# A change to a kernel

A Trainium2 kernel in raw Bass. Each change is traced through the code before it is run; then its result is given, and at the end why.

## The inputs

From the reference program:

~~~python
kernel_name = 'mk_xattn_ffn_d2_seqx_r8_2a8dde'
~~~

The reference program's inputs, by name, type and shape:

~~~text
x: float32 [2, 512, 128]
ctx_1024: float32 [2, 154, 128]
mask_BxS2_bk0: bool [2, 154]
L0_xattn_Wq: float32 [128, 128]
L0_xattn_bq: float32 [128]
L0_xattn_Wk: float32 [128, 128]
L0_xattn_bk: float32 [128]
L0_xattn_Wv: float32 [128, 128]
L0_xattn_bv: float32 [128]
L0_xattn_Wo: float32 [128, 128]
L0_xattn_bo: float32 [128]
L0_xattn_gamma: float32 [128]
L0_xattn_beta: float32 [128]
L0_ffn_wf: float32 [128, 128]
L0_ffn_uf: float32 [128, 128]
L0_ffn_bf: float32 [128]
L0_ffn_wi: float32 [128, 128]
L0_ffn_ui: float32 [128, 128]
L0_ffn_bi: float32 [128]
L0_ffn_wc: float32 [128, 128]
L0_ffn_uc: float32 [128, 128]
L0_ffn_bc: float32 [128]
L0_ffn_wo: float32 [128, 128]
L0_ffn_uo: float32 [128, 128]
L0_ffn_bo: float32 [128]
L0_ffn_in_c: float32 [128]
L1_xattn_Wq: float32 [128, 128]
L1_xattn_bq: float32 [128]
L1_xattn_Wkv: float32 [128, 256]
L1_xattn_bkv: float32 [256]
L1_xattn_Wo: float32 [128, 128]
L1_xattn_bo: float32 [128]
L1_ffn_Wg: float32 [128, 8]
L1_ffn_bg: float32 [8]
L1_ffn_W1: float32 [8, 128, 256]
L1_ffn_b1: float32 [8, 256]
L1_ffn_W2: float32 [8, 256, 128]
L1_ffn_b2: float32 [8, 128]
~~~

## The kernel

This version passes the check below. Parts that the changes do not touch are left out, as marked.

~~~python
from contextlib import ExitStack
import concourse.bass as bass
from concourse import mybir
P = 128
NB = 2
NJ = 4
T = NJ * P
TK = 154
KB = 32
TKP = P + KB
KR = TK - P
H = 16
HD = P // H
HG = 4
HQ = H // HG
GW = 32
HALVES = ((0, 9), (9, 7))
E = 8
HC = 2
BP = 64
EPS_LN = 1e-5
EPS_DEN = 1e-6
MASKED = -3e38
QK_SCALE = float(HD) ** -0.5
SLOTS = ((0, 0), (0, 1), (1, 0), (1, 1), (0, 2), (2, 0))
ROW_MASK = len(SLOTS) * HD
ROW_MAX = ROW_MASK + 1
ROWS_SCORE = ROW_MASK + 1
ROWS_ALL = ROW_MAX + 3
F32 = mybir.dt.float32
F32R = mybir.dt.float32r
BF16 = mybir.dt.bfloat16
U8 = mybir.dt.uint8
U32 = mybir.dt.uint32
ALU = mybir.AluOpType
ACT = mybir.ActivationFunctionType
AX = mybir.AxisListType
W_FFN = ("wf", "wi", "wc", "uf", "ui", "uc", "wo", "uo")
C_BQ0, C_BF, C_BI, C_BC, C_INC, C_BOF, C_BK1, C_BQ1, C_B1 = 0, 1, 2, 3, 4, 5, 6, 7, 8
N_COLS = C_B1 + E * HC
R_BO0, R_GAMMA, R_BETA, R_BO1, R_BG = 0, P, 2 * P, 3 * P, 4 * P
R_BK0, R_BV0, R_BV1 = R_BG + E, R_BG + E + P, R_BG + E + 2 * P
N_ROWS = R_BV1 + P
LN_X, LN_R, LN_X1, LN_X2, LN_X3 = range(5)
N_LN = 5
NJ_DVE = 2
T_NORM0, T_NORM1, T_NORM2, T_NORM3, T_TURN, T_PROJ, T_IN, T_GATE, T_PICK, T_COMB, T_NEXT = range(11)
UNIT_PE = {1: (0, T_NORM0), 3: (0, T_NORM1), 4: (0, T_NORM2), 5: (0, T_NORM3), 7: (0, T_TURN), 9: (0, T_PROJ),
           11: (1, T_NORM0), 13: (0, T_IN), 15: (0, T_GATE), 17: (0, T_COMB), 18: (1, T_NORM1), 21: (1, T_NORM2)}
UNIT_ACT = {8: (0, T_PROJ), 13: (0, T_IN), 15: (0, T_GATE), 18: (0, T_COMB)}
UNIT_DVE = {1: (0, T_NORM0), 3: (0, T_NORM1), 4: (0, T_NORM2), 5: (0, T_NORM3), 9: (0, T_PROJ), 11: (1, T_NORM0),
            12: (0, T_IN), 15: (0, T_GATE), 16: (0, T_PICK), 18: (1, T_NORM1), 21: (1, T_NORM2)}
TAIL_PE = {(0, 1): T_TURN, (0, 3): T_PROJ, (3, 0): T_IN, (3, 2): T_GATE, (5, 2): T_COMB}
TAIL_ACT = {(0, 1): T_PROJ, (2, 2): T_NEXT, (3, 0): T_IN, (4, 0): T_GATE, (5, 2): T_COMB}
TAIL_DVE = {(0, 3): T_PROJ, (2, 2): T_IN, (3, 3): T_GATE, (4, 2): T_PICK}
LN_X3_UNIT = 10
LAG = 4
def two_blocks(nc, x, ctxt, mask, w_ctx, w_l0, w_ffn, w_l1, cols, rows, w1, w2, b2, out):
    with ExitStack() as ctx:
        def sb(name, shape, dt=F32):
            return ctx.enter_context(nc.sbuf_tensor(name, shape, dt))
        bank = [ctx.enter_context(nc.psum_tensor(f"bank{i}", [P, 512], F32)) for i in range(8)]
        def sem(name):
            return ctx.enter_context(nc.semaphore(name))
        x_t = sb("x_t", [P, NB, NJ, P])
        ctx_t = sb("ctx_t", [P, NB, TKP])
        ctx_rep = sb("ctx_rep", [P, NB, HG, KB])
        mask_u = sb("mask_u", [1, NB, TKP], U8)
        mask_b = sb("mask_b", [1, NB, TKP], BF16)
        wc_s = sb("wc_s", [P, 4 * P])
        w0_s = sb("w0_s", [P, 2 * P])
        wf_s = sb("wf_s", [P, 8 * P])
        w3_s = sb("w3_s", [P, 2 * P + E])
        col = sb("col", [P, N_COLS])
        row = sb("row", [P, N_ROWS])
        w1_s = sb("w1_s", [P, E, HC * P])
        w2_s = w1_s[:].rearrange("p e (c d) -> p e c d", c=HC)
        w1_h = sb("w1_h", [P, E, HC * P], F32R)
        w1_l = sb("w1_l", [P, E, HC * P], F32R)
        w2_h = sb("w2_h", [P, E, HC, P], F32R)
        w2_l = sb("w2_l", [P, E, HC, P], F32R)
        b2_s = sb("b2_s", [3 * E, P])
        b2_r = sb("b2_r", [3 * E, P])
        b2_part = sb("b2_part", [3 * E, 3, P], BF16)
        pick_e = sb("pick_e", [3 * E, E, P], BF16)
        ident = sb("ident", [P, P])
        ident_b = sb("ident_b", [P, P], BF16)
        ones_b = sb("ones_b", [3, T], BF16)
        exp_warm = sb("exp_warm", [1, 1])
        m_half = sb("m_half", [P, NJ])
        iota_u = sb("iota_u", [P, E], U32)
        iota_f = sb("iota_f", [P, E])
        bq0_1 = sb("bq0_1", [P, 1])
        bq0_neg = sb("bq0_neg", [P, 1])
        gate0 = sb("gate0", [P, 3])
        gate1 = sb("gate1", [P, 3])
        c0_half = sb("c0_half", [P, 1])
        eps_den = sb("eps_den", [P, 1])
        v_done = sb("v_done", [1, 1])
        o_done = sb("o_done", [1, 1])
        stats = sb("stats", [P, N_LN, NB, NJ, 6])
        mv = sb("mv", [P, N_LN, NB, NJ, 2])
        vare = sb("vare", [P, N_LN, NB, NJ])
        rstd = sb("rstd", [P, N_LN, NB, NJ])
        neg_mean = sb("neg_mean", [P, N_LN, NB, NJ])
        mean_rstd = sb("mean_rstd", [P, N_LN, NB, NJ])
        k0 = sb("k0", [P, NB, 2, P])
        k0_b = sb("k0_b", [P, NB, 2, P])
        k0_m = sb("k0_m", [P, NB, 2, P])
        k0_e = sb("k0_e", [P, NB, 2, P])
        v0 = sb("v0", [P, NB, 2, P + 1])
        kv0 = sb("kv0", [P, NB, P + 1])
        a_n = sb("a_n", [P, NB, NJ, P])
        y_t = sb("y_t", [P, NB, NJ, P])
        x_beta = sb("x_beta", [P, NB, NJ, P])
        a_f = sb("a_f", [P, NB, T])
        q_m = sb("q_m", [P, NB, T])
        q_e = sb("q_e", [P, NB, T])
        q0 = sb("q0", [P, NB, T])
        den = q_e
        rden = q_m
        r_t = sb("r_t", [P, NB, NJ, P])
        x1 = sb("x1", [P, NB, NJ, P])
        z_n = a_n
        z_f = q0
        NPR = 2 * (HG + 1)
        prob = sb("prob", [P, NPR, T])
        g_act = prob[:, 0:NB * 3].rearrange("p (b g) t -> p b g t", b=NB)
        g_f = q_m
        g_i = q_e
        u_f = g_act[:, :, 0]
        cell = y_t[:].rearrange("p b j d -> p b (j d)")
        uo_half = sb("uo_half", [P, P])
# ... lines 134 to 140 left out
        NH = 2 * HC
# ... lines 142 to 145 left out
        q_stack = sb("q_stack", [P, H, T], BF16)
        k1 = g_act[:, 0, 1, 0:NB * TKP].rearrange("p (b k) -> p b k", b=NB)
        k_r1 = g_act[:, 0, 2, 0:NB * TKP].rearrange("p (b k) -> p b k", b=NB)
        k_part = g_act[:, 1, 1].bitcast(BF16)[:, 0:NB * 3 * TKP].rearrange("p (b s k) -> p b s k", b=NB, s=3)
        k_stack = sb("k_stack", [P, H, TKP], BF16)
        v1 = k0_m
        v_a = sb("v_a", [P, NB, H, GW])
        v_b = sb("v_b", [P, NB, HQ, HG * GW])
        nmax = sb("nmax", [P, NB, NJ, H])
        nm_r1 = sb("nm_r1", [P, NB, NJ, H])
        nm_part = [sb(f"nm_part{k}", [P, NB, NJ, 3, n], BF16) for k, (_, n) in enumerate(HALVES)]
        nm_f = [sb(f"nm_f{k}", [3 * n, T], BF16) for k, (_, n) in enumerate(HALVES)]
        o_ev = ((q_m[:, 0], q_m[:, 1], q_e[:, 0], q_e[:, 1]), (a_f[:, 0], a_f[:, 1], cell[:, 0], cell[:, 1]))
        rsum = sb("rsum", [P, NB, HQ, NJ * HG])
        o_t = z_n
        o_f = z_f
        x3 = r_t
        e_n = z_n
        e_f = z_f
        NEC = 3
        ec = sb("ec", [P, NEC, T])
        ec_h = sb("ec_h", [P, NEC, T], F32R)
        ec_l = sb("ec_l", [P, NEC, T], F32R)
        logit = sb("logit", [P, NB, NJ, E])
        top_v = sb("top_v", [P, NB, NJ, E])
        top_i = sb("top_i", [P, NB, NJ, E], U32)
        top_f = sb("top_f", [P, NB, NJ, E])
        gap = sb("gap", [P, NB, NJ])
        gap_e = sb("gap_e", [P, NB, NJ])
        gap_1 = sb("gap_1", [P, NB, NJ])
        w_top = sb("w_top", [P, NB, 2, NJ])
        hit1 = sb("hit1", [P, NB, NJ, E])
        hit2 = sb("hit2", [P, NB, NJ, E])
        hit1w = sb("hit1w", [P, NB, NJ, E])
        hit2w = sb("hit2w", [P, NB, NJ, E])
        comb = sb("comb", [P, NB, NJ, E])
        comb_r = sb("comb_r", [P, NB, NJ, E])
        comb_part = sb("comb_part", [P, NB, NJ, 3, E], BF16)
        comb_f = k0[0:3 * E].rearrange("p b c d -> p (b c d)").bitcast(BF16).rearrange("p (b t) -> p b t", b=NB)
        y_f = q_m
        res = x1
        ld_x = [sem(f"ld_x{b}") for b in range(NB)]
        ld_ctx = sem("ld_ctx")
        ld_row = sem("ld_row")
        ld_col = sem("ld_col")
        ld_mask = sem("ld_mask")
        ld_b2 = sem("ld_b2")
        ld_w0 = sem("ld_w0")
        ld_wf = sem("ld_wf")
        ld_w3 = sem("ld_w3")
        ld_w1 = sem("ld_w1")
        w1_based = sem("w1_based")
        ld_b1 = sem("ld_b1")
        ld_w2 = sem("ld_w2")
        pool_step = sem("pool_step")
        consts_ready = sem("consts_ready")
        dve_step = sem("dve_step")
        eps_ready = sem("eps_ready")
        a_bo_ready = sem("a_bo_ready")
        r_ready = sem("r_ready")
        bq0_ready = sem("bq0_ready")
        v_pad = sem("v_pad")
        v_ready = sem("v_ready")
        k1_ready = sem("k1_ready")
        den_ready = sem("den_ready")
        rden_ready = sem("rden_ready")
        b2_ready = sem("b2_ready")
        pad_ready = sem("pad_ready")
        mask_ready = sem("mask_ready")
        ctx_rep_ready = sem("ctx_rep_ready")
        var_ready = sem("var_ready")
        mean_ready = sem("mean_ready")
        rstd_ready = sem("rstd_ready")
        mean_rstd_ready = sem("mean_rstd_ready")
        ctx_a_mm = sem("ctx_a_mm")
        ctx_b_mm = sem("ctx_b_mm")
        k1_mm = sem("k1_mm")
        k0_neg = sem("k0_neg")
        k0_exp = sem("k0_exp")
        k0_ready = sem("k0_ready")
        v0_ready = sem("v0_ready")
        v1_ready = sem("v1_ready")
        kv0_mm = sem("kv0_mm")
        kv0_ready = sem("kv0_ready")
        gate_c_mm = sem("gate_c_mm")
        gate_c_ready = sem("gate_c_ready")
        k_parts = sem("k_parts")
        k_stacked = [sem(f"k_stacked{b}") for b in range(NB)]
        a_ready = sem("a_ready")
        a_ready_act = sem("a_ready_act")
        a_tr = sem("a_tr")
        a_f_ready = sem("a_f_ready")
        y_ready = sem("y_ready")
        q0_mm = sem("q0_mm")
        q0_neg = sem("q0_neg")
        q0_exp = sem("q0_exp")
        q0_ready = sem("q0_ready")
        num_mm = sem("num_mm")
        u_ready = sem("u_ready")
        att0_mm = sem("att0_mm")
        x_beta_ready = sem("x_beta_ready")
        z_ready = sem("z_ready")
        z_ready_act = sem("z_ready_act")
        z_tr = sem("z_tr")
        z_f_ready = sem("z_f_ready")
# ... lines 251 to 309 left out
        UPB = H + HQ
        UNITS = [(hq, i) for hq in range(HQ) for i in range(HG + 1)]
        UNITS_ALL = NB * UPB
        RING = (0, 1, 6, 7)
        PV = (4, 5)
        TB = (2, 3)
        XP = ((4, 5), (2, 3))
        OUT = ((0, slice(0, NJ), XP[0][1]), (1, slice(0, NJ // 2), XP[1][1]), (1, slice(NJ // 2, NJ), XP[0][0]))
        GROUPS = [(b, k, j, g, min(3, h0 + n - g)) for b in range(NB) for k, (h0, n) in enumerate(HALVES)
                  for j in range(NJ) for g in range(h0, h0 + n, 3)]
        END = [[sum(v[:2] <= (b, k) for v in GROUPS) for k in range(2)] for b in range(NB)]
        ITEMS = []
        for n in range(END[0][0], len(GROUPS)):
            ITEMS.append(n)
            for b in range(NB):
                for k in range(2):
                    if n + 1 == END[b][k] + 3:
                        ITEMS.append((b, k))
        ITEMS.append((1, 1))
        ALONE = 7
        PER_UNIT = {u: 1 + (u % 2 if u < UPB else 0) for u in range(UNITS_ALL)}
        def items_after(u):
            lo = ALONE + sum(PER_UNIT[v] for v in range(u)) if u >= 0 else 0
            return range(lo, min(len(ITEMS), lo + (PER_UNIT[u] if u >= 0 else ALONE)))
        def bank_of(n):
            return RING[n % 4] if n < END[0][0] else TB[ITEMS.index(n) % 2]
        def spread_bank(n):
            return XP[1][1] if n < 2 or n >= E else XP[0][1]
        def pv_done(u):
            return u // (HG + 1) * 2 + (2 if u % (HG + 1) == HG else 1)
        block = ctx.enter_context(nc.Block())
        @block.sync
        def _(sp):
            for b in range(NB):
                sp.dma_start(x_t[:, b], x[b].rearrange("(p j) d -> p j d", j=NJ)).then_inc(ld_x[b], 16)
            sp.dma_start(row[:], rows.partition_broadcast(P)).then_inc(ld_row, 16)
            sp.dma_start(w0_s[:], w_l0).then_inc(ld_w0, 16)
            sp.dma_start(wf_s[:], w_ffn).then_inc(ld_wf, 16)
            sp.dma_start(w3_s[:], w_l1).then_inc(ld_w3, 16)
            for p in range(3):
                sp.dma_start(b2_s[p * E:(p + 1) * E], b2).then_inc(ld_b2, 16)
            sp.dma_start(w1_s[:], w1.rearrange("e d h -> d e h")).then_inc(ld_w1, 16)
            sp.dma_start(w1_first[:], w1[:, 0, :].partition_broadcast(P)).then_inc(ld_w1, 16)
            sp.wait_ge(mask_ready, 1)
            for b in range(NB):
                sp.dma_start(q_stack[BP * b + ROW_MASK:BP * b + ROW_MASK + 1],
                             ones_b[0:1, :].rearrange("p (o t) -> p o t", o=1).broadcast_to([1, H, T]))\
                  .then_inc(q_stacked[b], 16)
                sp.dma_start(k_stack[BP * b + ROW_MAX:BP * b + ROW_MAX + 3],
                             ones_b[:, 0:TKP].rearrange("p (o t) -> p o t", o=1).broadcast_to([3, H, TKP]))\
                  .then_inc(k_stacked[b], 16)
            sp.wait_ge(k_parts, 1)
            for b in range(NB):
                for s, (_, kp) in enumerate(SLOTS):
                    sp.dma_start(k_stack[BP * b + HD * s:BP * b + HD * s + HD], k_part[:, b, kp])\
                      .then_inc(k_stacked[b], 16)
                sp.dma_start(k_stack[BP * b + ROW_MASK:BP * b + ROW_MASK + 1],
                             mask_b[0:1, b:b + 1, :].broadcast_to([1, H, TKP])).then_inc(k_stacked[b], 16)
            sp.wait_ge(w1_based, 4)
            sp.dma_start(w1_s[0:1].rearrange("q e (c p) -> q (e c) p", c=HC),
                         cols[:, C_B1:C_B1 + E * HC].rearrange("p (o v) -> o v p", o=1),
                         allow_slow_non_contiguous=True).then_inc(ld_b1, 16)
            for b in range(NB):
                for part in range(3):
                    sp.wait_ge(q_parts, 3 * b + part + 1)
                    for s, (qp, _) in enumerate(SLOTS):
                        if qp == part:
                            sp.dma_start(q_stack[BP * b + HD * s:BP * b + HD * s + HD], q_part[:, b, qp])\
                              .then_inc(q_stacked[b], 16)
            for b in range(NB):
                for k, (h0, n) in enumerate(HALVES):
                    sp.wait_ge(nm_f_ready, 2 * b + k + 1)
                    sp.dma_start(q_stack[BP * b + ROW_MAX:BP * b + ROW_MAX + 3, h0:h0 + n], nm_f[k][:])\
                      .then_inc(nm_stacked[b][k], 16)
            for k, (b, tiles, _) in enumerate(OUT):
                sp.wait_ge(res_ready, k + 1)
                sp.dma_start(out[b].rearrange("(p j) d -> p j d", j=NJ)[:, tiles], res[:, b, tiles]).then_inc(stored, 16)
            sp.wait_ge(stored, 16 * len(OUT))
        @block.gpsimd
        def _(pool):
            steps = [0]
            def link(ins):
                steps[0] += 1
                ins.then_inc(pool_step, 1)
                pool.wait_ge(pool_step, steps[0])
            link(pool.memset(ident[:], 0.0))
            link(pool.affine_select(out=ident[:], in_=ident[:], compare_op=ALU.not_equal, fill=1.0,
                                    base=0, pattern=[[-1, P]], channel_multiplier=1))
            pool.memset(m_half[:], -0.5).then_inc(consts_ready, 1)
            pool.tensor_copy(ident_b[:], ident[:]).then_inc(consts_ready, 1)
            pool.iota(iota_u[:], pattern=[[1, E]], base=0, channel_multiplier=0).then_inc(consts_ready, 1)
            pool.wait_ge(consts_ready, 3)
            def rstd_of(n, b):
                k = n * NB + b
                pool.wait_ge(var_ready, k + 1)
                pool.tensor_tensor(rstd[:, n, b], vare[:, n, b], m_half[:], ALU.pow).then_inc(rstd_ready, 1)
                pool.wait_ge(rstd_ready, k + 1)
                pool.wait_ge(mean_ready, k + 1)
                pool.tensor_tensor(mean_rstd[:, n, b], neg_mean[:, n, b], rstd[:, n, b], ALU.mult)\
                    .then_inc(mean_rstd_ready, 1)
            def weight_lo(k):
                pool.wait_ge(w_hi, k + 1)
                w, h, lo = (w1_s, w1_h, w1_l) if k < 4 else (w2_s, w2_h, w2_l)
                s = slice(2 * (k % 4), 2 * (k % 4) + 2)
                pool.tensor_tensor(lo[:, s], w[:, s], h[:, s].bitcast(F32), ALU.subtract).then_inc(w_lo, 1)
            def add_rows(dst, src, off, b, done):
                v = row[:, off:off + P].rearrange("p (o d) -> p o d", o=1).broadcast_to([P, NJ, P])
                pool.tensor_tensor(dst[:, b], src[:, b], v, ALU.add).then_inc(done, 1)
            for b in range(NB):
                rstd_of(LN_X, b)
            pool.wait_ge(ld_row, 16)
            for b in range(NB):
                pool.wait_ge(ld_x[b], 16)
                add_rows(x_beta, x_t, R_BETA, b, x_beta_ready)
            pool.wait_ge(k1_ready, 1)
            link(pool.tensor_copy(k_part[:, :, 0], k1[:]))
            link(pool.tensor_tensor(k_r1[:], k1[:], k_part[:, :, 0], ALU.subtract))
# ... lines 427 to 433 left out
            for k in range(4):
                s = slice(2 * k, 2 * k + 2)
                pool.tensor_tensor(w1_s[:, s], w1_s[:, s], w1_first[:, s], ALU.subtract).then_inc(w1_based, 1)
            for b in range(NB):
                rstd_of(LN_R, b)
# ... lines 439 to 461 left out
            def rows_of(k):
                return ident[0:3 * E, k * E:(k + 1) * E].rearrange("p (e o) -> p e o", o=1)\
                    .broadcast_to([3 * E, E, P])
            link(pool.tensor_tensor(pick_e[:], rows_of(0), rows_of(1), ALU.add))
# ... lines 466 to 473 left out
            def scaled_lo(n):
                pool.wait_ge(ec_hi, n + 1)
                pool.tensor_tensor(ec_l[:, n % NEC], ec[:, n % NEC], ec_h[:, n % NEC].bitcast(F32),
                                   ALU.subtract).then_inc(ec_lo, 1)
            def one_row(b):
                pool.wait_ge(logit_mm, b + 1)
                pool.memset(e_f[0:1, b], 1.0).then_inc(e_one, 1)
# ... lines 481 to 489 left out
                scaled_lo(n + NEC)
        @block.scalar
        def _(act):
            act.dma_start(ctx_t[:, :, 0:TK], ctxt).then_inc(ld_ctx, 16)
            act.dma_start(wc_s[:], w_ctx).then_inc(ld_ctx, 16)
            act.dma_start(col[:], cols).then_inc(ld_col, 16)
            act.dma_start(mask_u[:, :, 0:TK], mask).then_inc(ld_mask, 16)
            def copy_out(src, dst, ready, n, done):
                act.wait_ge(ready, n)
                nc.scalar.activation(dst, src, ACT.Copy).then_inc(done, 1)
            def weight_hi(k):
                act.wait_ge(ld_b1 if k < 4 else ld_w2, 16)
                w, h = (w1_s, w1_h) if k < 4 else (w2_s, w2_h)
                s = slice(2 * (k % 4), 2 * (k % 4) + 2)
                nc.scalar.activation(h[:, s], w[:, s], ACT.Copy).then_inc(w_hi, 1)
            def values_out(b):
                act.wait_ge(v0_ready, b + 1)
                nc.scalar.activation(v1[:, b, 0], bank[b][:, 2 * P:3 * P], ACT.Copy)
                nc.scalar.activation(v1[:, b, 1], bank[2 + b][:, 2 * P:3 * P], ACT.Copy).then_inc(v1_ready, 1)
            def normalise(n, b, src, dst, ready, first=NJ_DVE):
                act.wait_ge(mean_rstd_ready, n * NB + b + 1)
                for j in range(first, NJ):
                    last = nc.scalar.activation(dst[:, b, j], src(b, j), ACT.Identity,
                                                bias=mean_rstd[:, n, b, j:j + 1], scale=rstd[:, n, b, j:j + 1])
                last.then_inc(ready, 1)
            def key_exp(b):
                act.wait_ge(k0_neg, b + 1)
                nc.scalar.activation(k0_e[:, b], k0_m[:, b], ACT.Exp).then_inc(k0_exp, 1)
            def query_exp(b):
                act.wait_ge(q0_mm, b + 1)
                if b == 0:
                    act.wait_ge(bq0_ready, 1)
                nc.scalar.activation(q_m[:, b], bank[6 + b][:], ACT.Relu, bias=bq0_neg[:], scale=-1.0)\
                  .then_inc(q0_neg, 1)
                act.wait_ge(q0_neg, b + 1)
                nc.scalar.activation(q_e[:, b], q_m[:, b], ACT.Exp, scale=-1.0).then_inc(q0_exp, 1)
            def denominator(b):
                act.wait_ge(kv0_ready, b + 1)
                act.wait_ge(q0_ready, b + 1)
                nc.scalar.activation(den[:, b], q0[:, b], ACT.Identity, bias=eps_den[:],
                                     scale=kv0[:, b, P:P + 1]).then_inc(den_ready, 1)
            act.wait_ge(eps_ready, 1)
            nc.scalar.activation(exp_warm[:], eps_den[0:1, :], ACT.Exp)
            for b in range(NB):
                normalise(LN_X, b, lambda b, j: x_t[:, b, j], a_n, a_ready_act)
            key_exp(0)
            copy_out(bank[6][:], a_f[:, 0], a_tr, 1, a_f_ready)
            act.wait_ge(k1_mm, 1)
            act.wait_ge(ld_col, 16)
            nc.scalar.activation(k1[:], bank[5][:, 0:NB * TKP].rearrange("p (b k) -> p b k", b=NB), ACT.Identity,
                                 bias=col[:, C_BK1:C_BK1 + 1], scale=1.0).then_inc(k1_ready, 1)
            query_exp(0)
            key_exp(1)
            copy_out(bank[7][:], a_f[:, 1], a_tr, 2, a_f_ready)
            denominator(0)
            query_exp(1)
            values_out(0)
            values_out(1)
            denominator(1)
            act.wait_ge(ld_wf, 16)
            nc.scalar.activation(uo_half[:], wf_s[:, 7 * P:8 * P], ACT.Copy, scale=0.5).then_inc(uo_ready, 1)
            for k in range(4):
                weight_hi(k)
            act.wait_ge(r_ready, 2)
            normalise(LN_R, 1, lambda b, j: y_t[:, b, j], y_t, y_ready, 0)
            for b in range(NB):
                normalise(LN_X1, b, lambda b, j: x1[:, b, j], z_n, z_ready_act)
                if b == 0:
                    copy_out(bank[6][:], z_f[:, 0], z_tr, 1, z_f_ready)
            for b in range(NB):
                act.wait_ge(k_stacked[b], 16 * (len(SLOTS) + 2))
            for step in range(NB):
                bias = gate0 if step == 0 else gate1
                for g in range(3):
                    if step == 0 and g == 2:
                        copy_out(bank[7][:], z_f[:, 1], z_tr, 2, z_f_ready)
                    act.wait_ge(gates_mm, 3 * step + g + 1)
                    nc.scalar.activation(g_act[:, step, g], bank[3 * step + g][:], ACT.Tanh,
                                         bias=bias[:, g:g + 1], scale=1.0 if g == 2 else 0.5).then_inc(gates_act, 1)
            for b in range(NB):
                act.wait_ge(h_mm, b + 1)
                nc.scalar.activation(h_f[:, b], bank[b][:], ACT.Tanh, bias=col[:, C_BOF:C_BOF + 1],
                                     scale=1.0).then_inc(h_act, 1)
            for b in range(NB):
                normalise(LN_X2, b, lambda b, j: x2[:, b, j], s_n, s_ready_act)
                copy_out(bank[2 + b][:], s_f[:, b], s_tr, b + 1, s_f_ready)
            for k in range(4, 8):
                weight_hi(k)
            def max_out(b, k):
                n = 3 * HALVES[k][1]
                if b == 1:
                    act.wait_ge(nm_stacked[0][k], 16)
                src = bank[TB[ITEMS.index((b, k)) % 2]]
                copy_out(src[0:n, 0:T // 2].bitcast(BF16), nm_f[k][:], nm_tr, 2 * b + k + 1, nm_f_ready)
            def exps(u):
                act.wait_ge(st_mm, u + 1)
                if u >= NPR:
                    act.wait_ge(pv_mm, pv_done(u - NPR))
                nc.scalar.activation(prob[:, u % NPR], bank[RING[u % 4]][:], ACT.Exp).then_inc(prob_ready, 1)
            def group_out(m):
                b, hq = divmod(m, HQ)
                act.wait_ge(pv_mm, pv_done(b * UPB + hq * (HG + 1) + HG))
                nc.scalar.activation(o_ev[b][hq], bank[PV[m % 2]][:], ACT.Copy).then_inc(o_ev_ready, 1)
            def tail(b, piece):
                first = bank[TB[0]][:]
                if piece == T_PROJ:
                    copy_out(first, o_f[:, b], o_tr, b + 1, o_f_ready)
                elif piece == T_IN:
                    copy_out(first, e_f[:, b], e_tr, b + 1, e_f_ready)
                elif piece == T_NEXT:
                    normalise(LN_X3, b, lambda b, j: x3[:, b, j], e_n, e_ready_act)
# ... lines 601 to 603 left out
                elif piece == T_COMB:
                    copy_out(bank[TB[0]][0:3 * E, 0:T // 2].bitcast(BF16), comb_f[:, b], comb_tr, b + 1,
                             comb_f_ready)
            def scaled_hi(n):
                act.wait_ge(ec_ready, n + 1)
                nc.scalar.activation(ec_h[:, n % NEC], ec[:, n % NEC], ACT.Copy).then_inc(ec_hi, 1)
            def hidden(n, c):
                g = n * HC + c
                act.wait_ge(h1_mm, g + 1)
                if g >= NH:
                    act.wait_ge(y_mm, (g - NH) // HC + 1)
                nc.scalar.activation(hid_h[:, g % NH], bank[RING[g % 4]][:], ACT.Relu).then_inc(hid_hi, 1)
            act.wait_ge(q_stacked[1], 16 * (len(SLOTS) + 1))
            for u in range(-1, UNITS_ALL + LAG + 1):
                if 0 <= u < UNITS_ALL:
                    exps(u)
                if u < UNITS_ALL:
                    for i in items_after(u):
                        if isinstance(ITEMS[i], tuple):
                            max_out(*ITEMS[i])
                m, late = divmod(u - LAG - 1, HG + 1)
                if late == HG and m >= 0:
                    group_out(m)
                if u - UPB in UNIT_ACT:
                    tail(*UNIT_ACT[u - UPB])
                if u in (UNITS_ALL, UNITS_ALL + 2):
                    scaled_hi((u - UNITS_ALL) // 2)
            for c in range(HC):
                hidden(0, c)
            scaled_hi(2)
            for n in range(NB * E):
                for i in range(HC + 1):
                    if (n, i) in TAIL_ACT:
                        tail(1, TAIL_ACT[n, i])
                    if i < HC and n + 1 < NB * E:
                        hidden(n + 1, i)
                    elif i == HC and n + NEC < NB * E:
                        scaled_hi(n + NEC)
                if n == E:
                    copy_out(bank[XP[0][0]][:], y_f[:, 0], y_mm, E, y_f_ready)
            for k, (_, tiles, _) in enumerate(OUT[1:]):
                c = slice(tiles.start * P, tiles.stop * P)
                copy_out(bank[XP[1][0]][:, c], y_f[:, 1, c], y_mm, NB * E, y_f_ready)
        @block.tensor
        def _(pe):
            def transposes(dst, src, done):
                for j in range(NJ):
                    last = pe.transpose(dst[:, j * P:(j + 1) * P], src[:, j], ident[:])
                last.then_inc(done, 1)
            pe.wait_ge(ld_ctx, 32)
            pe.wait_ge(pad_ready, 1)
            for b in range(NB):
                pe.matmul(bank[b][:, 0:3 * P], ctx_t[:, b, 0:P], wc_s[:, 0:3 * P], start=True, stop=True)\
                  .then_inc(ctx_a_mm, 1)
                if b == 0:
                    pe.wait_ge(ctx_rep_ready, 1)
                pe.matmul(bank[2 + b][:, 0:3 * P], ctx_rep[:, b], wc_s[:, 0:3 * P], start=True, stop=True)\
                  .then_inc(ctx_b_mm, 1)
            pe.wait_ge(consts_ready, 3)
            for b in range(NB):
                pe.wait_ge(a_ready, b + 1)
                pe.wait_ge(a_ready_act, b + 1)
                transposes(bank[6 + b], a_n[:, b], a_tr)
                if b == 0:
                    pe.matmul(bank[5][:, 0:NB * TKP], wc_s[:, 3 * P:4 * P], ctx_t[:], start=True, stop=True)\
                      .then_inc(k1_mm, 1)
                pe.wait_ge(ld_w0, 16)
                pe.wait_ge(a_f_ready, b + 1)
                pe.matmul(bank[6 + b][:], w0_s[:, 0:P], a_f[:, b], start=True, stop=True).then_inc(q0_mm, 1)
                pe.wait_ge(k0_ready, b + 1)
                pe.wait_ge(v0_ready, b + 1)
                if b == 1:
                    pe.wait_ge(k1_ready, 1)
                o = bank[4 + b][:, 0:P + 1]
                pe.matmul(o, k0[:, b, 0], v0[:, b, 0], start=True, stop=False)
                pe.matmul(o, k0[0:KR, b, 1], v0[0:KR, b, 1], start=False, stop=True).then_inc(kv0_mm, 1)
            def numerator(b):
                pe.wait_ge(kv0_ready, b + 1)
                pe.wait_ge(q0_ready, b + 1)
                pe.matmul(bank[6 + b][:], kv0[:, b, 0:P], q0[:, b], start=True, stop=True).then_inc(num_mm, 1)
            def project(b):
                pe.wait_ge(u_ready, b + 1)
                for j in range(NJ):
                    last = pe.matmul(bank[4 + b][:, j * P:(j + 1) * P], u_f[:, b, j * P:(j + 1) * P],
                                     w0_s[:, P:2 * P], start=True, stop=True)
                last.then_inc(att0_mm, 1)
            numerator(0)
            numerator(1)
            project(0)
            pe.wait_ge(v1_ready, NB)
            pe.wait_ge(ld_wf, 16)
            pe.wait_ge(ld_col, 16)
            for g in range(3):
                last = pe.matmul(bank[1][:, g:g + 1], wf_s[:, (3 + g) * P:(4 + g) * P], col[:, C_INC:C_INC + 1],
                                 start=True, stop=True)
            last.then_inc(gate_c_mm, 1)
            project(1)
            pe.wait_ge(gate_c_ready, 1)
            pe.wait_ge(z_ready, 1)
            pe.wait_ge(z_ready_act, 1)
            transposes(bank[6], z_n[:, 0], z_tr)
            for step in range(NB):
                pe.wait_ge(z_f_ready, step + 1)
                for g in range(3):
                    mm = pe.matmul(bank[3 * step + g][:], wf_s[:, g * P:(g + 1) * P], z_f[:, step],
                                   start=True, stop=step == 0)
                    if step == 0:
                        mm.then_inc(gates_mm, 1)
                        if g == 1:
                            pe.wait_ge(z_ready, 2)
                            pe.wait_ge(z_ready_act, 2)
                            transposes(bank[7], z_n[:, 1], z_tr)
            for b in range(NB):
                pe.wait_ge(gates_act, b + 1)
                pe.matmul(bank[b][:], wf_s[:, 6 * P:7 * P], z_f[:, b], start=True, stop=False)
            pe.wait_ge(cell_ready, 1)
            for g in range(3):
                pe.matmul(bank[3 + g][:], wf_s[:, (3 + g) * P:(4 + g) * P], cell[:, 0], start=False, stop=True)\
                  .then_inc(gates_mm, 1)
            pe.wait_ge(uo_ready, 1)
            pe.wait_ge(cell_ready, 2)
            for b in range(NB):
                pe.matmul(bank[b][:], uo_half[:], cell[:, 1], start=False, stop=True).then_inc(h_mm, 1)
            for b in range(NB):
                pe.wait_ge(h_act, b + 1)
                for j in range(NJ):
                    last = pe.transpose(bank[6 + b][:, j * P:(j + 1) * P], h_f[:, b, j * P:(j + 1) * P], ident[:])
                last.then_inc(h_tr, 1)
            pe.wait_ge(gates_act, 6)
            pe.wait_ge(ld_w3, 16)
            for b in range(NB):
# ... lines 735 to 737 left out
                pe.wait_ge(s_f_ready, b + 1)
                pe.matmul(bank[4 + b][:], w3_s[:, 0:P], s_f[:, b], start=True, stop=True).then_inc(q1_mm, 1)
            def scores(n):
                b, _, j, h0, nh = GROUPS[n]
                for i in range(nh):
                    last = pe.matmul(bank[bank_of(n)][:, i * TK:(i + 1) * TK],
                                     q_stack[BP * b:BP * b + ROWS_SCORE, h0 + i, j * P:(j + 1) * P],
                                     k_stack[BP * b:BP * b + ROWS_SCORE, h0 + i, 0:TK], start=True, stop=True)
                last.then_inc(score_mm, 1)
            def max_turn(b, k):
                pe.wait_ge(nm_parts, 2 * b + k + 1)
                nm_ps = bank[TB[ITEMS.index((b, k)) % 2]][0:3 * HALVES[k][1], 0:T // 2].bitcast(BF16)
                for j in range(NJ):
                    last = pe.transpose(nm_ps[:, j * P:(j + 1) * P], nm_part[k][:, b, j], ident_b[:])
                last.then_inc(nm_tr, 1)
# ... lines 753 to 767 left out
            def st(u):
# ... lines 769 to 778 left out
                if i < HG:
                    last = pe.matmul(o[:], k_stack[BP * b:BP * b + ROWS_ALL, hq * HG + i, 0:P],
                                     q_stack[BP * b:BP * b + ROWS_ALL, hq * HG + i], start=True, stop=True)
                else:
                    for g in range(HG):
                        last = pe.matmul(o[KB * g:KB * g + KB], k_stack[BP * b:BP * b + ROWS_ALL, hq * HG + g, P:TKP],
                                         q_stack[BP * b:BP * b + ROWS_ALL, hq * HG + g], start=True, stop=True)
                last.then_inc(st_mm, 1)
            def pv(u):
# ... lines 788 to 794 left out
                if i == HG - 1:
# ... lines 796 to 800 left out
                    for g in range(HG):
                        last = pe.matmul(o[GW * g:GW * g + GW], v_a[:, b, hq * HG + g], prob[:, (u - i + g) % NPR],
                                         start=True, stop=False)
                else:
                    last = pe.matmul(o[:], v_b[:, b, hq], prob[:, u % NPR], start=False, stop=True)
                last.then_inc(pv_mm, 1)
            def tail(b, piece):
                first, second = (bank[i] for i in TB)
                if piece <= T_NORM3:
# ... lines 810 to 819 left out
                    for j in range(NJ):
                        last = pe.transpose(bank[TB[hq % 2]][:, j * P:(j + 1) * P],
                                            o_ev[b][hq][:, j * P:(j + 1) * P], ident[:])
                    last.then_inc(o_turned, 1)
                elif piece == T_TURN:
                    pe.wait_ge(o_ready, b + 1)
                    transposes(first, o_t[:, b], o_tr)
                elif piece == T_PROJ:
                    pe.wait_ge(o_f_ready, b + 1)
                    for j in range(NJ):
                        last = pe.matmul(second[:, j * P:(j + 1) * P], o_f[:, b, j * P:(j + 1) * P],
                                         w3_s[:, P:2 * P], start=True, stop=True)
                    last.then_inc(att1_mm, 1)
                elif piece == T_IN:
# ... lines 834 to 838 left out
                elif piece == T_GATE:
                    pe.wait_ge(e_f_ready, b + 1)
                    for j in range(NJ):
                        last = pe.matmul(second[:, j * E:(j + 1) * E], e_f[:, b, j * P:(j + 1) * P],
                                         w3_s[:, 2 * P:2 * P + E], start=True, stop=True)
                    last.then_inc(logit_mm, 1)
                elif piece == T_COMB:
# ... lines 846 to 850 left out
            def comb_spread(n):
                b, e = divmod(n, E)
                if e == 0:
                    pe.wait_ge(comb_f_ready, b + 1)
                pe.wait_ge(*((ec_ready, n) if n else (o_normed, HQ + 2)))
                if n == 2:
                    pe.wait_ge(o_ev_ready, NB * HQ)
                pe.matmul(bank[spread_bank(n)][:], pick_e[:, e], comb_f[:, b], start=True, stop=True)\
                  .then_inc(comb_b_mm, 1)
            def up(n, c):
# ... lines 861 to 869 left out
                wh, wl = w1_h[:, e, c * P:(c + 1) * P], w1_l[:, e, c * P:(c + 1) * P]
                pe.matmul(o, wh, ec_h[:, n % NEC], start=True, stop=False)
                pe.matmul(o, wh, ec_l[:, n % NEC], start=False, stop=False)
                pe.matmul(o, wl, ec_h[:, n % NEC], start=False, stop=True).then_inc(h1_mm, 1)
            def down(n, c):
                b, e = divmod(n, E)
# ... lines 876 to 888 left out
            def y_turn(k):
                b, tiles, to = OUT[k]
                pe.wait_ge(y_f_ready, k + 1)
                for j in range(tiles.start, tiles.stop):
                    last = pe.transpose(bank[to][:, j * P:(j + 1) * P], y_f[:, b, j * P:(j + 1) * P], ident[:])
                last.then_inc(y_tr, 1)
            pe.wait_ge(q_stacked[0], 16 * (len(SLOTS) + 1))
# ... lines 896 to 932 left out
        def _(dve):
            steps = [0]
            def link(ins):
                steps[0] += 1
                ins.then_inc(dve_step, 1)
                dve.wait_ge(dve_step, steps[0])
            def ln_stats(n, b, src):
                for j in range(NJ):
                    last = dve.bn_stats(stats[:, n, b, j], src[:, j])
                link(last)
                for j in range(NJ):
                    last = dve.bn_aggr(mv[:, n, b, j], stats[:, n, b, j])
                link(last)
                dve.tensor_scalar(vare[:, n, b], mv[:, n, b, :, 1], EPS_LN, None, ALU.add).then_inc(var_ready, 1)
                dve.tensor_scalar(neg_mean[:, n, b], mv[:, n, b, :, 0], -1.0, None, ALU.mult).then_inc(mean_ready, 1)
            def ln_apply(n, b, src, dst, tiles=NJ):
                dve.wait_ge(rstd_ready, n * NB + b + 1)
                for j in range(tiles):
                    last = dve.scalar_tensor_tensor(out=dst[:, b, j], in0=src[:, b, j], scalar=mv[:, n, b, j, 0:1],
                                                    in1=rstd[:, n, b, j:j + 1].broadcast_to([P, P]),
                                                    op0=ALU.subtract, op1=ALU.mult)
                return last
            def by_tile(ap):
                return ap.rearrange("p (j d) -> p j d", j=NJ)
            dve.memset(ctx_t[:, :, TK:TKP], 0.0).then_inc(pad_ready, 1)
            dve.memset(eps_den[:], EPS_DEN).then_inc(eps_ready, 1)
            dve.memset(v0[:, :, :, P:P + 1], 1.0)
# ... lines 960 to 965 left out
            for g in range(HG):
                last = dve.tensor_copy(ctx_rep[:, :, g], ctx_t[:, :, P:TKP])
            last.then_inc(ctx_rep_ready, 1)
            dve.wait_ge(ld_x[1], 16)
            ln_stats(LN_X, 1, x_t[:, 1])
            dve.wait_ge(ld_col, 16)
            dve.tensor_scalar(bq0_1[:], col[:, C_BQ0:C_BQ0 + 1], 1.0, None, ALU.add)
            dve.tensor_scalar(bq0_neg[:], col[:, C_BQ0:C_BQ0 + 1], -1.0, None, ALU.mult).then_inc(bq0_ready, 1)
            link(dve.memset(v_b[:], 0.0))
            dve.memset(v_a[:, :, :, HD:HD + 1], 1.0)
# ... lines 976 to 982 left out
            def keys_values(b):
                dve.wait_ge(ctx_a_mm, b + 1)
                dve.tensor_tensor(k0_b[:, b, 0], bank[b][:, 0:P], row[:, R_BK0:R_BK0 + P], ALU.add)
                dve.wait_ge(ctx_b_mm, b + 1)
                link(dve.tensor_tensor(k0_b[:, b, 1], bank[2 + b][:, 0:P], row[:, R_BK0:R_BK0 + P], ALU.add))
                dve.tensor_scalar(k0_m[:, b], k0_b[:, b], 0.0, None, ALU.min).then_inc(k0_neg, 1)
                dve.tensor_tensor(v0[:, b, 0, 0:P], bank[b][:, P:2 * P], row[:, R_BV0:R_BV0 + P], ALU.add)
                dve.tensor_tensor(v0[:, b, 1, 0:P], bank[2 + b][:, P:2 * P], row[:, R_BV0:R_BV0 + P],
                                  ALU.add).then_inc(v0_ready, 1)
            def keys_phi(b):
                dve.wait_ge(k0_exp, b + 1)
                dve.scalar_tensor_tensor(out=k0[:, b], in0=k0_b[:, b], scalar=1.0, in1=k0_e[:, b],
                                         op0=ALU.add, op1=ALU.max).then_inc(k0_ready, 1)
            def state(b):
                dve.wait_ge(kv0_mm, b + 1)
                dve.tensor_copy(kv0[:, b], bank[4 + b][:, 0:P + 1]).then_inc(kv0_ready, 1)
            def queries_phi(b):
                dve.wait_ge(q0_exp, b + 1)
                dve.scalar_tensor_tensor(out=q0[:, b], in0=bank[6 + b][:], scalar=bq0_1[:], in1=q_e[:, b],
                                         op0=ALU.add, op1=ALU.max).then_inc(q0_ready, 1)
            def reciprocal(b):
                dve.wait_ge(den_ready, b + 1)
                dve.reciprocal(rden[:, b], den[:, b]).then_inc(rden_ready, 1)
            def quotient(b):
                dve.wait_ge(rden_ready, b + 1)
                dve.wait_ge(num_mm, b + 1)
                dve.tensor_tensor(u_f[:, b], bank[6 + b][:], rden[:, b], ALU.mult).then_inc(u_ready, 1)
# ... lines 1010 to 1023 left out
            def residual(b):
                dve.wait_ge(att0_mm, b + 1)
                dve.wait_ge(a_bo_ready, b + 1)
                dve.tensor_tensor(y_t[:, b], by_tile(bank[4 + b][:]), y_t[:, b], ALU.add).then_inc(r_ready, 1)
                dve.wait_ge(r_ready, b + 1)
                ln_stats(LN_R, b, y_t[:, b])
            residual(0)
            dve.wait_ge(gate_c_mm, 1)
            dve.tensor_tensor(gate0[:, 2:3], bank[1][:, 2:3], col[:, C_BC:C_BC + 1], ALU.add)
            dve.tensor_scalar(gate0[:, 0:1], bank[1][:, 0:1], col[:, C_BF:C_BF + 1], 0.5, ALU.add, ALU.mult)
            dve.tensor_scalar(gate0[:, 1:2], bank[1][:, 1:2], col[:, C_BI:C_BI + 1], 0.5, ALU.add, ALU.mult)
            dve.tensor_scalar(gate1[:, 0:2], col[:, C_BF:C_BF + 2], 0.5, None, ALU.mult)
            dve.tensor_copy(gate1[:, 2:3], col[:, C_BC:C_BC + 1])
            dve.tensor_scalar(c0_half[:], col[:, C_INC:C_INC + 1], 0.5, None, ALU.mult).then_inc(gate_c_ready, 1)
            residual(1)
            gamma = row[:, R_GAMMA:R_GAMMA + P].rearrange("p (o d) -> p o d", o=1).broadcast_to([P, NJ, P])
# ... lines 1040 to 1079 left out
            for b in range(NB):
                dve.wait_ge(q1_mm, b + 1)
                link(dve.tensor_scalar(q1[:, b], bank[4 + b][:], col[:, C_BQ1:C_BQ1 + 1], QK_SCALE, ALU.add,
                                       ALU.mult))
                dve.tensor_copy(q_part[:, b, 0], q1[:, b]).then_inc(q_parts, 1)
# ... lines 1085 to 1089 left out
            def maximum(n):
# ... lines 1091 to 1093 left out
                dve.tensor_reduce(nmax[:, b, j, h0:h0 + nh], src.rearrange("p (h k) -> p h k", k=TK),
                                  AX.X, ALU.max, negate=True).then_inc(max_taken, 1)
                if n + 1 == END[b][k]:
                    h0, nh = HALVES[k]
# ... lines 1098 to 1143 left out
                    def pick(k):
                        return top_f[:, b, :, k:k + 1].broadcast_to([P, NJ, E])
                    def weight(k):
                        return w_top[:, b, k].rearrange("p (j o) -> p j o", o=1).broadcast_to([P, NJ, E])
# ... lines 1148 to 1161 left out
            def scaled(n):
                b = n // E
                dve.wait_ge(comb_b_mm, n + 1)
                dve.wait_ge(e_one, b + 1)
                if n >= NEC:
                    dve.wait_ge(h1_mm, (n - NEC + 1) * HC)
                dve.tensor_tensor(ec[:, n % NEC], bank[spread_bank(n)][:], e_f[:, b], ALU.mult).then_inc(ec_ready, 1)
            def hidden_lo(g):
                dve.wait_ge(hid_hi, g + 1)
                dve.scalar_tensor_tensor(out=hid_l[:, g % NH], in0=bank[RING[g % 4]][:], scalar=0.0,
                                         in1=hid_h[:, g % NH].bitcast(F32), op0=ALU.max, op1=ALU.subtract)\
                   .then_inc(hid_lo, 1)
            def finish(k):
                b, tiles, to = OUT[k]
                dve.wait_ge(y_tr, k + 1)
                dve.tensor_tensor(res[:, b, tiles], by_tile(bank[to][:])[:, tiles], x3[:, b, tiles], ALU.add)\
                   .then_inc(res_ready, 1)
# ... lines 1179 to 1206 left out
def kernel(**inputs):
# ... lines 1208 to 1211 left out
    def by_feature(m):
        return m.reshape(m.shape[:-1] + (H, HD)).swapaxes(-1, -2).reshape(m.shape)
# ... lines 1214 to 1216 left out
    laid = {
# ... lines 1218 to 1223 left out
        "w_l1": np.concatenate([by_feature(a["L1_xattn_Wq"]), a["L1_xattn_Wo"], a["L1_ffn_Wg"]], axis=1),
        "cols": np.stack([a["L0_xattn_bq"], a["L0_ffn_bf"], a["L0_ffn_bi"], a["L0_ffn_bc"], a["L0_ffn_in_c"],
                          a["L0_ffn_bo"], by_feature(bk1), by_feature(a["L1_xattn_bq"]), *b1], axis=1),
        "rows": np.concatenate([a["L0_xattn_bo"], a["L0_xattn_gamma"], a["L0_xattn_beta"], a["L1_xattn_bo"],
# ... lines 1228 to 1234 left out
    for name, v in laid.items():
        v = np.ascontiguousarray(v)
        arrays[f"in_{name}"] = v
        args.append(nc.dram_tensor(f"in_{name}", v.shape, mybir.dt.from_np(v.dtype), kind="ExternalInput").ap())
    args.append(nc.dram_tensor("out_x", (NB, T, P), F32, kind="ExternalOutput").ap())
# ... lines 1240 to 1243 left out
~~~

## The check

Each version is built for the chip and then run in the instruction-level simulator with its race detector on. The run must end, and the outputs must be finite and agree with the reference within bounds. A version can fail by a data race, a semaphore race, a deadlock, NaN or inf, wrong values, a read of memory that it has not written, or a refusal by the build. The simulator fills memory that was never written with NaN and refuses most reads of bytes that still belong to an earlier tile.

## Change 1, to the kernel above

~~~diff
--- before.py
+++ after.py
@@ -79,6 +79,7 @@
         w1_l = sb("w1_l", [P, E, HC * P], F32R)
         w2_h = sb("w2_h", [P, E, HC, P], F32R)
         w2_l = sb("w2_l", [P, E, HC, P], F32R)
+        b1_t = sb("b1_t", [E * HC, P])
         b2_s = sb("b2_s", [3 * E, P])
         b2_r = sb("b2_r", [3 * E, P])
         b2_part = sb("b2_part", [3 * E, 3, P], BF16)
@@ -196,6 +197,7 @@
         ld_w1 = sem("ld_w1")
         w1_based = sem("w1_based")
         ld_b1 = sem("ld_b1")
+        b1_ready = sem("b1_ready")
         ld_w2 = sem("ld_w2")
         pool_step = sem("pool_step")
         consts_ready = sem("consts_ready")
@@ -366,9 +368,8 @@
                 sp.dma_start(k_stack[BP * b + ROW_MASK:BP * b + ROW_MASK + 1],
                              mask_b[0:1, b:b + 1, :].broadcast_to([1, H, TKP])).then_inc(k_stacked[b], 16)
             sp.wait_ge(w1_based, 4)
-            sp.dma_start(w1_s[0:1].rearrange("q e (c p) -> q (e c) p", c=HC),
-                         cols[:, C_B1:C_B1 + E * HC].rearrange("p (o v) -> o v p", o=1),
-                         allow_slow_non_contiguous=True).then_inc(ld_b1, 16)
+            sp.wait_ge(b1_ready, 1)
+            sp.dma_start(w1_s[0:1].rearrange("q e (c p) -> q (e c) p", c=HC), b1_t[:]).then_inc(ld_b1, 16)
             for b in range(NB):
                 for part in range(3):
                     sp.wait_ge(q_parts, 3 * b + part + 1)
@@ -538,6 +539,7 @@
             act.wait_ge(ld_col, 16)
             nc.scalar.activation(k1[:], bank[5][:, 0:NB * TKP].rearrange("p (b k) -> p b k", b=NB), ACT.Identity,
                                  bias=col[:, C_BK1:C_BK1 + 1], scale=1.0).then_inc(k1_ready, 1)
+            copy_out(bank[5][0:E * HC, T - P:T], b1_t[:], k1_mm, 1, b1_ready)
             query_exp(0)
             key_exp(1)
             copy_out(bank[7][:], a_f[:, 1], a_tr, 2, a_f_ready)
@@ -665,15 +667,16 @@
                 pe.wait_ge(a_ready_act, b + 1)
                 transposes(bank[6 + b], a_n[:, b], a_tr)
                 if b == 0:
-                    pe.matmul(bank[5][:, 0:NB * TKP], wc_s[:, 3 * P:4 * P], ctx_t[:], start=True, stop=True)\
-                      .then_inc(k1_mm, 1)
+                    pe.matmul(bank[5][:, 0:NB * TKP], wc_s[:, 3 * P:4 * P], ctx_t[:], start=True, stop=True)
+                    pe.wait_ge(ld_col, 16)
+                    pe.transpose(bank[5][0:E * HC, T - P:T], col[:, C_B1:C_B1 + E * HC], ident[:]).then_inc(k1_mm, 1)
                 pe.wait_ge(ld_w0, 16)
                 pe.wait_ge(a_f_ready, b + 1)
                 pe.matmul(bank[6 + b][:], w0_s[:, 0:P], a_f[:, b], start=True, stop=True).then_inc(q0_mm, 1)
                 pe.wait_ge(k0_ready, b + 1)
                 pe.wait_ge(v0_ready, b + 1)
                 if b == 1:
-                    pe.wait_ge(k1_ready, 1)
+                    pe.wait_ge(b1_ready, 1)
                 o = bank[4 + b][:, 0:P + 1]
                 pe.matmul(o, k0[:, b, 0], v0[:, b, 0], start=True, stop=False)
                 pe.matmul(o, k0[0:KR, b, 1], v0[0:KR, b, 1], start=False, stop=True).then_inc(kv0_mm, 1)
~~~

### Trace

**Step 1. The hunks.**
- Buffer: `b1_t`, `[E * HC, P]` = [16, 128] F32, 512 bytes per partition on partitions 0-15.
- Semaphore: `b1_ready`.
- SP: the strided DMA from `cols` in DRAM becomes a wait on `b1_ready` and a DMA `b1_t` -> `w1_s[0:1]`, still incrementing `ld_b1`.
- ACT: a `copy_out` from `bank[5][0:16, 384:512]` to `b1_t`, waiting `k1_mm` >= 1 and incrementing `b1_ready`.
- PE, b == 0: `k1_mm` moves from the k1 matmul to a new transpose of `col[:, 8:24]` into `bank[5][0:16, 384:512]`, behind a wait on `ld_col`.
- PE, b == 1: the wait `k1_ready` 1 becomes `b1_ready` 1.

**Step 2. Space.** Growth is 512 bytes. Allocations (among them the one behind `hid_h`) are in lines left out, so the total cannot be formed. The verdict does not rest on it.

**Step 3. Is the transpose legal, and is its shape right?** C_B1 = 8 and E * HC = 16, so the input is `col[:, 8:24]` = [128, 16], and N_COLS = 24 keeps it in bounds. With `ident` [128, 128], the product in.T @ ident is [16, 128]. The output is partitions 0-15, columns T - P = 384 to 512. All three are F32. The output is 512 bytes inside one 2 KiB bank. It starts at partition 0, which is a legal column tile. Legal.

**Step 4. Are the transpose's operands ready?** `ident` is built by two linked Pool instructions, after which the three `consts_ready` increments come. PE passes `pe.wait_ge(consts_ready, 3)` before the loop. `col` has one writer, `act.dma_start(col[:], cols).then_inc(ld_col, 16)`, and the new `pe.wait_ge(ld_col, 16)` stands directly in front of the read. One DMA feeds that semaphore, so 16 means it is complete. Both operands are closed.

**Step 5. Does the transpose damage the k1 product in the same bank?** The k1 matmul writes columns 0 to NB * TKP = 2 * 160 = 320. The transpose begins at 384, leaving 64 columns between. Clearing of written-bits could reach the whole bank on quadrant 0. The Trainium skill's PSUM page says that such a clear removes bits and not data, and that bytes not written stay readable by ScalarE. The k1 product is one complete matmul with `start=True, stop=True`, and nothing accumulates onto it later. The values of k1 survive.

**Step 6. Does `k1_mm` = 1 still cover the k1 matmul?** The increment now sits on the transpose, the next PE array instruction. The skill's TensorE page states that MATMULs start and complete in program order, and a transpose is a MATMUL with a mode on. So `k1_mm` at 1 means both outputs have landed. `act.wait_ge(k1_mm, 1)` stands before the k1 activation, and `copy_out` waits for it again. PE is no longer writing bank 5 when ACT reads it.

**Step 7. May PE overwrite bank 5 too early?** For b = 0, the kv0 matmuls go to `bank[4]`, and queries go to bank 6. For b = 1, transposes and queries go to bank 7, then kv0 goes to `bank[5][:, 0:129]`. That write overlaps columns 0-128 of the k1 product and shares the bank with columns 384-511. Two ACT reads must be finished: the k1 activation and the copy. PE waits on `b1_ready`. The k1 activation is in front of the copy on ACT, and ACT is a strict FIFO by the skill's pages. Is completion of the copy also completion of the activation? The read-write bubble exposed between ScalarE instructions gives only about 93 ns of overlap at ACTIVATE boundaries, so FIFO start order alone deserves a second look.

**Step 8. Closing step 7.** The k1 activation streams 320 elements and the copy 128 through one pipelined datapath at one element per cycle, so the copy's elements enter after all of the first one's. The copy's last read therefore follows the activation's last read, and its increment fires on completion. `values_out` leans on the same order: its first activation carries no increment, and `v1_ready` on the second stands for both before PE writes bank 1. The replaced wait covers both reads.

**Step 9. Readers of k1.** Pool still waits `pool.wait_ge(k1_ready, 1)`, and the activation still carries `.then_inc(k1_ready, 1)`. The removed PE wait guarded bank 5 only; no PE instruction in the printed lines reads `k1` itself.

**Step 10. `b1_t` and the SP DMA.** The writer is the ACT copy over the whole [16, 128], with `b1_ready` at 1 after it. There is one increment, and the waits ask for 1. SP waits `w1_based` 4, after the four Pool subtractions in `w1_s`, then `b1_ready` 1. Thus row 0 of `w1_s` is neither being read nor written by Pool when the DMA starts. ACT's `weight_hi` for k < 4 waits `ld_b1` 16, with a single DMA feeding it.

**Step 11. Do the DMA shapes agree?** The destination is `q (e c) p` = [1, 16, 128] and the source is [16, 128]: 2048 elements each, of one dtype. Ranks differ. The kernel already moves `q_part[:, b, qp]` [128, 512] into a `q_stack` slice [8, 16, 512], and `nm_f[k]` [27, 512] into [3, 9, 512], so a source whose partitions fold into a destination's (partition, row) pair is accepted. The destination's first dim is one partition, with later steps of 128 elements inside its row of 2048. The source steps partitions in dim 0 alone. The last dim is contiguous on both sides, so dropping `allow_slow_non_contiguous` costs nothing.

**Step 12. Are the values in the same order?** The old source gave, for v and p, `cols[p, 8 + v]`. The transpose gives `b1_t[v, p] = col[p, 8 + v]`. The destination index is v = e * 2 + c in both. Same F32 values, carried by transpose and by an F32 copy.

**Step 13. Can the new waits close a cycle?** PE needs `ld_col`, whose DMA ACT issues among its first four instructions. ACT reaches the k1 wait after `key_exp(0)` and the `a_tr` 1 copy; key_exp needs `k0_neg` 1 from DVE, fed by ctx matmuls before this loop. PE has issued the b = 0 transposes before the new one. ACT then does both bank 5 reads before `query_exp(0)`, which needs `q0_mm` 1; PE gets there with `a_f_ready` 1, already given. PE's wait on `b1_ready` at b = 1 needs only the ACT copy, long before `denominator(0)`. SP's wait is met by the same copy, and `weight_hi(0)` comes later on ACT. There is no cycle.

**Step 14. Weighing.** No fault was found. The riskiest access is the kv0 matmul for b = 1 into bank 5, which must follow two ACT reads; `pe.wait_ge(b1_ready, 1)` behind the in-order ACT pair closes it. Residual doubt lies in the unseen space total and the rank of the DMA. The forecast is that this version passes.

Verdict before the run: it passes the check (chance of passing: 91 in 100).

### Result

The version passed the check. It also gave the right result on a Trainium2 chip.

## Why change 1 passed

A near version failed with a data race:

~~~text
PsumBankConflict: PSUM bank conflict (core 0): Activation READ(bank5) and the earlier PE WRITE(bank5) both use PSUM bank 5, partitions 0-31, and nothing orders them: the earlier instruction is PE instruction #10 and engine Activation is only synchronized with PE instructions through #9.
Prior Instruction I-711 :  PE Matmult wait:S[ld_col]>=16 out=[dt.float32@bank5_set+384:[[512, 16], [1, 128]]] in=[dt.float32@ident_set:[[128, 128], [1, 128]], dt.float32@col_set+8:[[24, 128], [1, 16]]] start_tensor_calc=True stop_tensor_calc=True is_transpose=True tile_size=(128, 32) tile_position=(0, 0)  update:S[b1_mm]++1
[cut]
~~~

From that version to this one:

~~~diff
--- before.py
+++ after.py
@@ -198,5 +198,4 @@
         w1_based = sem("w1_based")
         ld_b1 = sem("ld_b1")
-        b1_mm = sem("b1_mm")
         b1_ready = sem("b1_ready")
         ld_w2 = sem("ld_w2")
@@ -541,5 +540,5 @@
             nc.scalar.activation(k1[:], bank[5][:, 0:NB * TKP].rearrange("p (b k) -> p b k", b=NB), ACT.Identity,
                                  bias=col[:, C_BK1:C_BK1 + 1], scale=1.0).then_inc(k1_ready, 1)
-            copy_out(bank[5][0:E * HC, T - P:T], b1_t[:], b1_mm, 1, b1_ready)
+            copy_out(bank[5][0:E * HC, T - P:T], b1_t[:], k1_mm, 1, b1_ready)
             query_exp(0)
             key_exp(1)
@@ -669,8 +668,7 @@
                 transposes(bank[6 + b], a_n[:, b], a_tr)
                 if b == 0:
-                    pe.matmul(bank[5][:, 0:NB * TKP], wc_s[:, 3 * P:4 * P], ctx_t[:], start=True, stop=True)\
-                      .then_inc(k1_mm, 1)
+                    pe.matmul(bank[5][:, 0:NB * TKP], wc_s[:, 3 * P:4 * P], ctx_t[:], start=True, stop=True)
                     pe.wait_ge(ld_col, 16)
-                    pe.transpose(bank[5][0:E * HC, T - P:T], col[:, C_B1:C_B1 + E * HC], ident[:]).then_inc(b1_mm, 1)
+                    pe.transpose(bank[5][0:E * HC, T - P:T], col[:, C_B1:C_B1 + E * HC], ident[:]).then_inc(k1_mm, 1)
                 pe.wait_ge(ld_w0, 16)
                 pe.wait_ge(a_f_ready, b + 1)
~~~

The place most easily broken is bank 5 between PE and ACT. PE writes the k1 product in columns 0 to 319, then the transpose in columns 384 to 511 on partitions 0-15. The ranges are disjoint, but bank and quadrant are shared. The PSUM page's rule decides: PE writing and ScalarE reading one bank and quadrant together is a collision, disjoint columns included.

In the near version the k1 matmul carried `.then_inc(k1_mm, 1)` and the transpose only incremented `b1_mm`. ACT passed `act.wait_ge(k1_mm, 1)` and could read bank 5 while the transpose wrote it. The message fits: four context matmuls, four transposes and the k1 matmul make PE #9, the transpose is #10, and ACT was synchronized only through #9. The reader is likely the k1 activation, since the copy waited on `b1_mm`; the cut message does not print it.

Here the increment sits on the transpose: `ident[:]).then_inc(k1_mm, 1)`. By the TensorE page matmuls complete in program order, so `k1_mm` at 1 covers both writes before either ACT read. Afterwards `pe.wait_ge(b1_ready, 1)` holds back the b = 1 write of bank 5 until the copy, behind the k1 activation in ACT's queue, has completed. The chip result was right; no chip run of the near version is shown.

The trace in hindsight. Step 6 decided it: the moved increment covers matmul and transpose, so "PE is no longer writing bank 5 when ACT reads it". That is the near version's fault, though step 14 ranks the later kv0 write as riskiest. Step 7 is false where "The read-write bubble exposed between ScalarE instructions gives only about 93 ns of overlap": the bubble is latency exposed between instructions, and the 93 ns is a separate measurement of back-to-back ACTIVATEs. Step 11 gives `q_part[:, b, qp]` as [128, 512] from a definition in left-out lines. The pass settles that the build accepts the DMA from [16, 128] into [1, 16, 128] and that space sufficed, the two doubts of step 14. Step 8's ordering of the two reads passed the checker.

To carry over. When a second PE write is added to a PSUM bank that ScalarE reads, in the same quadrant, check that what the first reader waits on covers that write too (here the increment sits on it), or that the write is held back until the read has completed, even where the columns are disjoint.
